# A change to a kernel

A Trainium2 kernel in raw Bass. Each change is traced through the code before it is run; then its result is given, and at the end why.

## The inputs

From the reference program:

~~~python
kernel_name = 'mk_gnn_resnorm_d2_gnn_r8_cd8d7b'
~~~

The reference program's inputs, by name, type and shape:

~~~text
x: float32 [1250, 1024]
src: int32 [40000]
dst: int32 [40000]
edge_type_2: int32 [40000]
L0_gnn_ln_weight: float32 [1024]
L0_gnn_W_rel: float32 [2, 1024, 286]
L0_gnn_W_root: float32 [1024, 286]
L0_gnn_conv_bias: float32 [286]
L0_gnn_wo_weight: float32 [286, 1024]
L1_gnn_ln_in_g: float32 [1024]
L1_gnn_ln_in_b: float32 [1024]
L1_gnn_W1: float32 [1024, 512]
L1_gnn_b1: float32 [512]
L1_gnn_W2: float32 [512, 256]
L1_gnn_b2: float32 [256]
L1_gnn_layer_Wa: float32 [3, 256, 256]
L1_gnn_layer_ba: float32 [3, 256]
L1_gnn_layer_Wb: float32 [3, 256, 256]
L1_gnn_layer_bb: float32 [3, 256]
L1_gnn_layer_ng: float32 [3, 256]
L1_gnn_layer_nb: float32 [3, 256]
L1_gnn_Wd1: float32 [256, 512]
L1_gnn_bd1: float32 [512]
L1_gnn_Wd2: float32 [512, 1024]
L1_gnn_bd2: float32 [1024]
L1_gnn_out_g: float32 [1024]
L1_gnn_out_b: float32 [1024]
~~~

## The kernel

This version passes the check below. Parts that the changes do not touch are left out, as marked.

~~~python
from contextlib import ExitStack
import concourse.bass as bass
from concourse import mybir
ALU = mybir.AluOpType
ACT = mybir.ActivationFunctionType
AX = mybir.AxisListType
F32 = mybir.dt.float32
F16 = mybir.dt.float16
BF16 = mybir.dt.bfloat16
I32 = mybir.dt.int32
N, D, E = 1250, 1024, 40000
P = 125
T = N // P
KD = D // 128
R, F = 2, 286
FW = 3 * F
FB = [128, 128, F - 256]
J = 4
G = E // (P * J)
GP = G + 4
W = 32
NW = -(-N // W)
C = T * W
ND = N + W
H1, HB, L = 512, 256, 3
K1, K2 = H1 // 128, HB // 128
FAR = 4096
UG = G // T
CH = [(0, 500), (500, 500), (1000, 250)]
EPS0, EPS = 1e-6, 1e-5
def graph_kernel(nc, x, src, dst, typ, ln_w, w_rel, w_root, conv_b, wo, g_in, b_in, w1, b1, w2, b2,
                 wa, ba, wb, bb, ng, nb, wd1, bd1, wd2, bd2, g_out, b_out, out):
    with ExitStack() as ctx:
# ... lines 34 to 36 left out
        def size(shape, dt):
            n = 2 if dt in (F16, BF16) else 4
            for k in shape[1:]:
                n *= k
            return -(-n // 32) * 32
        def stack(base, items):
            got = []
            for name, shape, dt in items:
                got.append(at(base, name, shape, dt))
                base += size(shape, dt)
            return got, base
        (adj, ident, eps0, epsc, ones, xt, seln, zero, rc), base = stack(top[0], [
            ("adj", [P, R, T, ND], F32), ("ident", [128, 128], F32), ("eps0", [P, 1], F32),
            ("epsc", [P, 1], F32), ("ones", [P, 1], F32), ("xt", [P, D], F32), ("seln", [1, 2], I32), ("zero", [P, 1], F32), ("rc", [P, 2, 2], F32)])
# ... lines 51 to 58 left out
        p1 = base
# ... lines 60 to 66 left out
             ("small1", [P, 8], F32)])
        (x1, wo_s, cb_b, ybuf, yT, mv, small2, st2), end2 = stack(p1, [
            ("x1", [P, T, D], F32), ("wo_s", [128, 3, D], F32), ("cb_b", [P, F], F32),
            ("ybuf", [P, 5, F], F32), ("yT", [128, 3, P], F32), ("mv", [P, T, 2], F32),
            ("small2", [P, 2, T + 2], F32), ("st2", [P, 2, 6], F32)])
        adj1 = top[0] + size([P, T, ND], F32)
        adj1_end = top[0] + size([P, R, T, ND], F32)
        (w1_s, w2_s, xh, hT, r1T, zT), end3 = stack(adj1, [
# ... lines 75 to 77 left out
        (wd1_s, wd2_s, dT, h3T), end5 = stack(adj1, [
            ("wd1_s", [128, K2, H1], F32), ("wd2_s", [128, K1, D], F32),
            ("dT", [128, K1, 2 * P], F32), ("h3T", [128, K2, 2 * P], F32)])
        (h, wa_s, wb_s, rT, bb_b, ng_b, nb_b), end4 = stack(y_base, [
            ("h", [P, T, HB], F32), ("wa_s", [128, K2, HB], F32), ("wb_s", [128, K2, HB], F32),
            ("rT", [128, K2, N], F32), ("bb_b", [P, L, HB], F32), ("ng_b", [P, L, HB], F32),
            ("nb_b", [P, L, HB], F32)])
        (b2_b, g_c, b_c, b1_c, ba_c, bd1_c, zt, st4, small4, mv4), end4b = stack(max(end1, end2), [
            ("b2_b", [P, HB], F32), ("g_c", [128, KD], F32), ("b_c", [128, KD], F32),
            ("b1_c", [128, K1], F32), ("ba_c", [128, K2], F32), ("bd1_c", [128, K1], F32),
            ("zt", [P, 4, HB], F32), ("st4", [P, 2, 6], F32), ("small4", [P, 8], F32), ("mv4", [P, 2, 2], F32)])
        assert end4 <= p1, (end4, p1)
        assert end4b <= nc.sbuf_usable_end, (end1, end2, end4b)
        (bd2_b, go_b, bo_b, ot), end5b = stack(p1 + size([P, T, D], F32), [
            ("bd2_b", [P, D], F32), ("go_b", [P, D], F32), ("bo_b", [P, D], F32), ("ot", [P, D], F32)])
        (ot2, ot3), end5c = stack(end5, [("ot2", [P, D], F32), ("ot3", [P, D], F32)])
        assert end5b <= end4b - size([P, HB], F32)
        pb = ctx.enter_context(nc.psum_tensor("banks", [128, 8, 512], F32))
        def sem(name):
            return ctx.enter_context(nc.semaphore(name))
# ... lines 98 to 101 left out
        def spread(a):
            return a.rearrange("(o d) -> o d", o=1).broadcast_to([P, a.shape[0]])
        x_t, out_t = tiled(x), tiled(out)
        consts_in, edges_in, x_in, w_in = sem("consts_in"), sem("edges_in"), sem("x_in"), sem("w_in")
        wo_in, w12_in, wab_in, wd_in, rows_in = (sem("wo_in"), sem("w12_in"), sem("wab_in"),
                                                 sem("wd_in"), sem("rows_in"))
# ... lines 108 to 111 left out
        xn_sq, xn_sd, xn_rstd, xn_ready = sem("xn_sq"), sem("xn_sd"), sem("xn_rstd"), sem("xn_ready")
        xnT_ps, xnT_copied, proj_mm, y_copied = (sem("xnT_ps"), sem("xnT_copied"), sem("proj_mm"),
                                                 sem("y_copied"))
# ... lines 115 to 120 left out
        adj_sum, adj_self, yT_ps, yT_copied, wo_mm, res_done, res_stats, res_mv = (
            sem(n) for n in ("adj_sum", "adj_self", "yT_ps", "yT_copied", "wo_mm", "res_done",
                             "res_stats", "res_mv"))
        ln1_sd, ln1_rstd, ln1_shift, x1_ready, x1_stats, x1_mv, ln2_sd, ln2_rstd, ln2_shift = (
            sem(n) for n in ("ln1_sd", "ln1_rstd", "ln1_shift", "x1_ready", "x1_stats", "x1_mv",
                             "ln2_sd", "ln2_rstd", "ln2_shift"))
        xh_ready, xhT_ps, hT_lo, hT_hi, r1_mm, r1_done, h_mm, h_done = (
            sem(n) for n in ("xh_ready", "xhT_ps", "hT_lo", "hT_hi", "r1_mm", "r1_done", "h_mm",
                             "h_done"))
        z_mm, z_lo, z_hi, wa_mm, r_lo, r_hi, wb_mm, z_b, z_stats, z_mv, z_sd, z_rstd = (
            sem(n) for n in ("z_mm", "z_lo", "z_hi", "wa_mm", "r_lo", "r_hi", "wb_mm", "z_b",
                             "z_stats", "z_mv", "z_sd", "z_rstd"))
        z_norm, z_gain, z_bias = sem("z_norm"), sem("z_gain"), sem("z_bias")
        h3T_ps, h3T_done, d1_mm, d1_done, d2_mm, xb_done, o_sum, o_stats, o_mv, o_sd, o_rstd = (
            sem(n) for n in ("h3T_ps", "h3T_done", "d1_mm", "d1_done", "d2_mm", "xb_done", "o_sum",
                             "o_stats", "o_mv", "o_sd", "o_rstd"))
        o_norm, o_gain, o_bias, o_res, f_stats, f_mv, f_sd, f_rstd, f_done, out_done = (
            sem(n) for n in ("o_norm", "o_gain", "o_bias", "o_res", "f_stats", "f_mv", "f_sd",
                             "f_rstd", "f_done", "out_done"))
        def window(b):
            return pb[0:P, 2 * b:2 * b + 2, 0:C].rearrange("p r (b w) -> p r b w", w=W)
        def wait_apart(eng, s, value):
            eng.wait_ge(s, 1)
            eng.wait_ge(s, value)
        block = ctx.enter_context(nc.Block())
        @block.sync
        def _(sp):
# ... lines 148 to 163 left out
            with sp.Fori(1, T) as t:
                sp.wait_ge(xn_ready, t)
                sp.dma_start(xt[:], x_t[bass.ds(t, 1)].rearrange("o p d -> (o p) d")).then_inc(x_in, 16)
            sp.wait_ge(xn_ready, T)
            sp.dma_start(xt[:], x_t[0]).then_inc(x_in, 16)
            sp.wait_ge(adj_done, 1)
            sp.wait_ge(proj_mm, 1 + T)
            sp.dma_start(wo_s[:, 0:2, :], wo[0:256].rearrange("(k p) d -> p k d", p=128)).then_inc(wo_in, 16)
            sp.dma_start(wo_s[0:FB[2], 2, :], wo[256:F]).then_inc(wo_in, 16)
            sp.dma_start(cb_b[:], spread(conv_b)).then_inc(wo_in, 16)
# ... lines 174 to 194 left out
                    sp.dma_start(wd2_s[:], wd2.rearrange("(k p) f -> p k f", p=128)).then_inc(wd_in, 16)
                    for a, d in ((bd2_b, bd2), (go_b, g_out), (bo_b, b_out)):
                        sp.dma_start(a[:], spread(d)).then_inc(wd_in, 16)
            with sp.Fori(0, T) as t:
                sp.wait_ge(f_done, 1 + t + 1)
                sp.dma_start(out_t[bass.ds(t, 1)].rearrange("o p d -> (o p) d"), ot[:]).then_inc(out_done, 16)
            sp.wait_ge(out_done, 16 + 16 * T)
        @block.gpsimd
        def _(pool):
# ... lines 204 to 209 left out
            pool.iota(iota_c[:], [[1, R * C]], base=0, channel_multiplier=0,
                      allow_small_or_imprecise_dtypes=True).then_inc(iotas, 1)
            pool.memset(adj[:, 0], 0.0).then_inc(adj_zero, 1)
            pool.wait_ge(ln2_shift, 1)
            pool.wait_ge(adj_sum, T)
            for t in range(T):
                if t >= 2:
                    pool.wait_ge(xhT_ps, 2 * t - 2)
                pool.tensor_scalar(xh[:, t % 2], x1[:, t], small2[:, 0, t:t + 1], small2[:, 1, t:t + 1],
                                   ALU.mult, ALU.add).then_inc(xh_ready, 1)
            pool.wait_ge(wd_in, 80)
            with pool.Fori(0, T) as t:
                a = x1[:, bass.ds(t, 1)].rearrange("p o d -> p (o d)")
                pool.wait_ge(o_sum, 1 + t)
                pool.tensor_tensor(ot2[:], a, bd2_b[:], ALU.add).then_inc(xb_done, 1)
        @block.scalar
        def _(act):
            for s in (xnT_copied, y_copied, hT_lo, r1_done, d1_done,):
# ... lines 228 to 231 left out
            def root_norm(t):
                act.wait_ge(x_in, (t + 1) * 16)
                act.activation(xn[:], xt[:], ACT.Square, accum_out=small1[:, 0:1]).then_inc(xn_sq, 1)
                act.wait_ge(xn_sq, t + 1)
                act.activation(small1[:, 1:2], small1[:, 0:1], ACT.Sqrt, bias=eps0[:, 0:1],
                               scale=1.0 / D).then_inc(xn_sd, 1)
                act.wait_ge(xn_rstd, t + 1)
                act.activation(xn[:], xt[:], ACT.Copy, scale=small1[:, 2:3]).then_inc(xn_ready, 1)
            def tile_of_1(t, last):
                for q in range(2):
                    act.wait_ge(xnT_ps, t * 2 + q + 1)
                    if q == 0:
                        act.wait_ge(proj_mm, 1 + t)
                    for i in range(4):
                        k = 4 * q + i
                        ins = act.activation(xnT[:, k], pb[:, 7, i * P:(i + 1) * P], ACT.Copy,
                                             scale=lnw[:, k:k + 1])
                    ins.then_inc(xnT_copied, 1)
                if not last:
                    root_norm(t + 1)
                wait_apart(act, proj_mm, 1 + t + 1)
                yt = y[:, bass.ds(t, 1)].rearrange("p o f -> p (o f)")
                act.copy(yt[:, 0:F], pb[0:P, 4, 0:F])
                act.copy(yt[:, F:2 * F], pb[0:P, 5, 0:F])
                act.copy(yt[:, 2 * F + 1:3 * F + 1], pb[0:P, 6, 0:F]).then_inc(y_copied, 1)
            act.wait_ge(consts_in, 16 * 6)
            root_norm(0)
            act.wait_ge(codes_ready, 1)
            with act.Fori(0, T - 1) as t:
                tile_of_1(t, False)
            tile_of_1(T - 1, True)
            def elu_parts_of(t):
                act.wait_ge(neg_part, t + 1)
                act.activation(ybuf[:, 2], ybuf[:, 1], ACT.Exp)
                act.activation(ybuf[:, 3], ybuf[:, 0], ACT.Relu).then_inc(elu_parts, 1)
            def turned(t):
                act.wait_ge(yT_ps, t + 1)
                act.wait_ge(wo_mm, 1 + t)
                act.copy(yT[:, 0:2].rearrange("p k n -> p (k n)"), pb[:, 4, 0:2 * P])
                act.copy(yT[0:FB[2], 2], pb[0:FB[2], 4, 2 * P:3 * P]).then_inc(yT_copied, 1)
            elu_parts_of(0)
            with act.Fori(0, T - 1) as t:
                turned(t)
                elu_parts_of(t + 1)
            turned(T - 1)
            act.wait_ge(res_mv, T)
            act.activation(small2[:, 0, 0:T], mv[:, :, 1], ACT.Sqrt, bias=epsc[:, 0:1]).then_inc(ln1_sd, 1)
            act.wait_ge(ln1_shift, 1)
            for t in range(T):
                act.activation(x1[:, t], x1[:, t], ACT.Identity, scale=small2[:, 0, t:t + 1],
                               bias=small2[:, 1, t:t + 1]).then_inc(x1_ready, 1)
            act.wait_ge(x1_mv, T)
            act.activation(small2[:, 0, 0:T], mv[:, :, 1], ACT.Sqrt, bias=epsc[:, 0:1]).then_inc(ln2_sd, 1)
            act.wait_ge(adj_sum, T)
            with act.Fori(0, T // 2) as c:
                act.wait_ge(r1_mm, 1 + c * K1)
# ... lines 288 to 298 left out
            def layer(i):
                act.wait_ge(z_mm, i + 1)
                for c, (c0, n) in enumerate(CH):
                    act.copy(zT[:, 0, c0:c0 + n], pb[:, c, 0:n]).then_inc(z_lo, 1)
                for c, (c0, n) in enumerate(CH):
                    act.wait_ge(wa_mm, i * 6 + 2 * c + 1)
                    act.activation(rT[:, 0, c0:c0 + n], pb[:, c, 0:n], ACT.Relu,
                                   bias=ba_c[:, 0:1]).then_inc(r_lo, 1)
                for t in range(T):
                    act.wait_ge(z_mv, i * T + t + 1)
                    act.activation(small4[:, 2 + t % 2:3 + t % 2], mv4[:, t % 2, 1:2], ACT.Sqrt,
                                   bias=epsc[:, 0:1]).then_inc(z_sd, 1)
            with act.Fori(0, L) as i:
                layer(i)
            def out_norm(t):
                act.wait_ge(o_mv, t + 1)
                act.activation(small4[:, 4:5], mv4[:, 0, 1:2], ACT.Sqrt, bias=epsc[:, 0:1]).then_inc(o_sd, 1)
                act.wait_ge(f_mv, t + 1)
                act.activation(small4[:, 5:6], mv4[:, 1, 1:2], ACT.Sqrt, bias=epsc[:, 0:1]).then_inc(f_sd, 1)
            with act.Fori(0, T // 2) as c:
                act.wait_ge(d1_mm, 1 + c * K1)
                for u in range(2):
# ... lines 321 to 325 left out
                for f in range(K1):
                    act.wait_ge(d1_mm, 1 + c * K1 + f + 1)
                    act.activation(dT[:, f], pb[:, 1 + f % 2, 0:2 * P],
                                   ACT.Relu, bias=bd1_c[:, f:f + 1]).then_inc(d1_done, 1)
                for u in range(2):
                    out_norm(c * 2 + u)
        @block.tensor
        def _(pe):
            for s in (proj_mm, wo_mm, r1_mm, h_mm, d1_mm, d2_mm,):
# ... lines 335 to 343 left out
            def count(b):
                for j in range(J):
                    for r in range(R):
                        ins = pe.matmul(pb[0:P, 2 * b + r, 0:C], oh_low[:, b, j], oh_code[:, b, j, r * C:(r + 1) * C],
                                        start=(j == 0), stop=(j == J - 1))
                return ins
            pe.wait_ge(codes_ready, 1)
            pe.wait_ge(w_in, 48)
            share = {2: [0, 1], 3: [2], 4: [3, 4], 5: [5], 6: [6], 7: [7]}
            with pe.Fori(0, T) as t:
                for u in range(UG):
                    pe.wait_ge(onehots, t * UG + u + 1)
                    pe.wait_ge(counts_free, t * UG + u + 1)
                    count(u % 2).then_inc(counts_mm, 1)
                    if u < 2:
                        if u == 0:
                            pe.wait_ge(xn_ready, t + 1)
                        pe.wait_ge(xnT_copied, 1 + t * 2 + u)
                        for i in range(4):
                            k = 4 * u + i
                            ins = pe.transpose(pb[:, 7, i * P:(i + 1) * P], xn[:, k * 128:(k + 1) * 128],
                                               ident[0:P, 0:P])
                        ins.then_inc(xnT_ps, 1)
                    for k in share.get(u, ()):
                        if k == 0:
                            pe.wait_ge(y_copied, 1 + t)
                        if k % 4 == 0:
                            pe.wait_ge(xnT_copied, 1 + t * 2 + k // 4 + 1)
                        for n in range(3):
                            ins = pe.matmul(pb[0:P, 4 + n, 0:F], xnT[:, k], w_all[:, k, n * F:(n + 1) * F],
                                            start=(k == 0), stop=(k == KD - 1))
                        if k == KD - 1:
                            ins.then_inc(proj_mm, 1)
            far = pe.value_load(seln[0:1, 0:1], min_val=0, max_val=1)
            with pe.If(far > 0):
                with pe.Fori(0, NW * G) as i:
                    pe.wait_ge(s_onehots, i + 1)
                    count(0).then_inc(s_counts_mm, 1)
            def project(t):
                pe.wait_ge(elu_done, t + 1)
                f0 = 0
                for i, n in enumerate(FB):
                    ins = pe.transpose(pb[0:n, 4, i * P:(i + 1) * P], ybuf[:, 4, f0:f0 + n], ident[0:P, 0:P])
                    f0 += n
                ins.then_inc(yT_ps, 1)
                pe.wait_ge(yT_copied, t + 1)
                if t > 0:
                    pe.wait_ge(res_done, t)
                for q in range(2):
                    for i, n in enumerate(FB):
                        ins = pe.matmul(pb[0:P, 5 + q], yT[0:n, i], wo_s[0:n, i, q * 512:(q + 1) * 512],
                                        start=(i == 0), stop=(i == 2))
                ins.then_inc(wo_mm, 1)
# ... lines 397 to 409 left out
                if t > 0:
                    project(t - 1)
            project(T - 1)
            pe.wait_ge(w12_in, 32)
            with pe.Fori(0, T // 2) as c:
                for u in range(2):
                    pe.wait_ge(xh_ready, c * 2 + u + 1)
                    pe.wait_ge(hT_lo, 1 + c * 2)
                    pe.wait_ge(hT_hi, 1 + c * 2)
                    for q in range(2):
                        for i in range(4):
                            k = 4 * q + i
                            ins = pe.transpose(pb[:, 2 * u + q, i * P:(i + 1) * P],
                                               xh[:, u, k * 128:(k + 1) * 128], ident[0:P, 0:P])
                        ins.then_inc(xhT_ps, 1)
                pe.wait_ge(hT_lo, 1 + c * 2 + 2)
                pe.wait_ge(hT_hi, 1 + c * 2 + 2)
                pe.wait_ge(r1_done, 1 + c * K1)
                for f in range(K1):
                    if f >= 2:
                        pe.wait_ge(r1_done, 1 + c * K1 + f - 1)
                    for k in range(KD):
                        ins = pe.matmul(pb[:, 4 + f % 2, 0:2 * P],
                                        w1_s[:, k, f * 128:(f + 1) * 128], hT[:, k],
                                        start=(k == 0), stop=(k == KD - 1))
                    ins.then_inc(r1_mm, 1)
                pe.wait_ge(r1_done, 1 + c * K1 + K1)
                pe.wait_ge(h_done, 1 + c * 2)
                for u in range(2):
                    for k in range(K1):
                        ins = pe.matmul(pb[0:P, 6 + u, 0:HB], r1T[:, k, u * P:(u + 1) * P], w2_s[:, k],
                                        start=(k == 0), stop=(k == K1 - 1))
                    ins.then_inc(h_mm, 1)
            def aggregate(s):
                for f in range(K2):
                    for c, (c0, n) in enumerate(CH):
                        ins = pe.matmul(pb[:, 3 * f + c, 0:n], h[:, s, f * 128:(f + 1) * 128],
# ... lines 447 to 512 left out
                    ins.then_inc(d2_mm, 1)
        @block.vector
        def _(dve):
            for s in (hT_hi, h_done, z_b, o_sum, f_done,):
                dve.sem_inc(s, 1)
            dve.memset(eps0[:], EPS0).then_inc(small_set, 1)
            dve.memset(epsc[:], EPS).then_inc(small_set, 1)
# ... lines 520 to 575 left out
            def tile_of_1(t, last):
                base = nc.values_load_multi_w_load_instructions(
                    mini[0:1, bass.ds(t * UG, UG)], engines=[mybir.EngineType.DVE], min_val=0, max_val=N - 1)[1]
                for u in range(UG):
                    if u == 4 and not last:
                        dve.wait_ge(xn_sd, t + 2)
                        dve.reciprocal(small1[:, 2:3], small1[:, 1:2]).then_inc(xn_rstd, 1)
                    g = t * UG + u
                    dve.wait_ge(counts_mm, g + 1)
                    dve.wait_ge(counts_free, g + 2)
                    place = adj[:, :, :, bass.ds(base[u], W)]
                    dve.tensor_tensor(place, place, window(u % 2), ALU.add).then_inc(counts_free, 1)
                    build(g + 2, u % 2, low_of, code_of).then_inc(onehots, 1)
# ... lines 589 to 637 left out
            def residual(t):
                dve.wait_ge(wo_mm, 1 + t + 1)
                dve.wait_ge(x_in, 16 * (T + t + 1))
                dve.scalar_tensor_tensor(x1[:, t], xt[:], 2.0, pb[0:P, 5:7].rearrange("p a b -> p (a b)"),
                                         ALU.mult, ALU.add).then_inc(res_done, 1)
                dve.wait_ge(res_done, t + 1)
                dve.bn_stats(st2[:, 0], x1[:, t, 0:512])
                dve.bn_stats(st2[:, 1], x1[:, t, 512:D]).then_inc(res_stats, 1)
                dve.wait_ge(res_stats, t + 1)
                dve.bn_aggr(mv[:, t], st2[:].rearrange("p a b -> p (a b)")).then_inc(res_mv, 1)
                dve.wait_ge(res_mv, t + 1)
            for t in range(T):
                relations(t, t % 2, t == 0)
                if t > 0:
                    residual(t - 1)
            residual(T - 1)
            def shift(sd, rstd, done):
                dve.wait_ge(sd, 1)
                dve.reciprocal(small2[:, 0, 0:T], small2[:, 0, 0:T]).then_inc(rstd, 1)
                dve.wait_ge(rstd, 1)
                dve.scalar_tensor_tensor(small2[:, 1, 0:T], mv[:, :, 0], -1.0, small2[:, 0, 0:T],
                                         ALU.mult, ALU.mult).then_inc(done, 1)
            shift(ln1_sd, ln1_rstd, ln1_shift)
            dve.wait_ge(ln1_shift, 1)
            for t in range(T):
                dve.wait_ge(x1_ready, t + 1)
                dve.bn_stats(st2[:, 0], x1[:, t, 0:512])
                dve.bn_stats(st2[:, 1], x1[:, t, 512:D]).then_inc(x1_stats, 1)
                dve.wait_ge(x1_stats, t + 1)
                dve.bn_aggr(mv[:, t], st2[:].rearrange("p a b -> p (a b)")).then_inc(x1_mv, 1)
                dve.wait_ge(x1_mv, t + 1)
            shift(ln2_sd, ln2_rstd, ln2_shift)
            with dve.Fori(0, T // 2) as c:
                dve.wait_ge(r1_mm, 1 + c * K1)
                for u in range(2):
# ... lines 673 to 682 left out
            def row(a, i):
                return a[:, bass.ds(i, 1)].rearrange("p o d -> p (o d)")
            def layer(i):
# ... lines 686 to 700 left out
                    dve.bn_aggr(mv4[:, t % 2], st4[:, t % 2]).then_inc(z_mv, 1)
                def update(t):
                    v = i * T + t + 1
                    dve.wait_ge(z_sd, v)
                    dve.reciprocal(small4[:, t % 2:t % 2 + 1], small4[:, 2 + t % 2:3 + t % 2]).then_inc(z_rstd, 1)
                    dve.wait_ge(z_rstd, v)
                    dve.tensor_scalar(zt[:, 2], zt[:, t % 2], mv4[:, t % 2, 0:1], small4[:, t % 2:t % 2 + 1],
                                      ALU.subtract, ALU.mult).then_inc(z_norm, 1)
                    dve.wait_ge(z_norm, v)
                    dve.tensor_tensor(zt[:, 3], zt[:, 2], row(ng_b, i), ALU.mult).then_inc(z_gain, 1)
                    dve.wait_ge(z_gain, v)
                    dve.tensor_tensor(zt[:, 3], zt[:, 3], row(nb_b, i), ALU.add).then_inc(z_bias, 1)
                    dve.wait_ge(z_bias, v)
                    dve.scalar_tensor_tensor(h[:, t], zt[:, 3], 0.0, h[:, t], ALU.max, ALU.add).then_inc(h_done, 1)
                stats(0)
                for t in range(T):
                    if t + 1 < T:
                        stats(t + 1)
                    update(t)
            with dve.Fori(0, L) as i:
                layer(i)
            def chain(ins, s, t):
                ins.then_inc(s, 1)
                wait_apart(dve, s, t + 1)
            def stats_of(a, m, s_stats, s_mv, t):
                dve.bn_stats(st2[:, 0], a[:, 0:512])
                chain(dve.bn_stats(st2[:, 1], a[:, 512:D]), s_stats, t)
                dve.bn_aggr(mv4[:, m], st2[:].rearrange("p a b -> p (a b)")).then_inc(s_mv, 1)
            with dve.Fori(0, T // 2) as c:
                for u in range(2):
                    t = c * 2 + u
                    dve.wait_ge(d2_mm, 1 + t + 1)
                    dve.wait_ge(xb_done, t + 1)
                    dve.wait_ge(f_done, 1 + t)
                    chain(dve.tensor_tensor(ot3[:], pb[0:P, 3 + 2 * u:5 + 2 * u].rearrange("p a b -> p (a b)"), ot2[:],
                                            ALU.add), o_sum, t + 1)
                    stats_of(ot3, 0, o_stats, o_mv, t)
                    dve.wait_ge(o_sd, t + 1)
                    chain(dve.reciprocal(small4[:, 6:7], small4[:, 4:5]), o_rstd, t)
                    chain(dve.tensor_scalar(ot3[:], ot3[:], mv4[:, 0, 0:1], small4[:, 6:7], ALU.subtract, ALU.mult), o_norm, t)
                    chain(dve.tensor_tensor(ot3[:], ot3[:], go_b[:], ALU.mult), o_gain, t)
                    chain(dve.tensor_tensor(ot3[:], ot3[:], bo_b[:], ALU.add), o_bias, t)
                    chain(dve.tensor_tensor(ot3[:], ot3[:], x1[:, bass.ds(t, 1)].rearrange("p o d -> p (o d)"), ALU.add), o_res, t)
                    stats_of(ot3, 1, f_stats, f_mv, t)
                    dve.wait_ge(f_sd, t + 1)
                    chain(dve.reciprocal(small4[:, 7:8], small4[:, 5:6]), f_rstd, t)
                    dve.wait_ge(out_done, 16 + t * 16)
                    dve.tensor_scalar(ot[:], ot3[:], mv4[:, 1, 0:1], small4[:, 7:8], ALU.subtract,
                                      ALU.mult).then_inc(f_done, 1)
_INS = ['x', 'src', 'dst', 'edge_type_2', 'L0_gnn_ln_weight', 'L0_gnn_W_rel', 'L0_gnn_W_root',
        'L0_gnn_conv_bias', 'L0_gnn_wo_weight', 'L1_gnn_ln_in_g', 'L1_gnn_ln_in_b', 'L1_gnn_W1',
# ... lines 752 to 754 left out
def kernel(**inputs):
# ... lines 756 to 761 left out
    for name in _INS:
        a = _np.ascontiguousarray(inputs[name])
        arrays[f"in_{name}"] = a
        args.append(nc.dram_tensor(f"in_{name}", a.shape, _mybir.dt.from_np(a.dtype), kind="ExternalInput").ap())
    out = nc.dram_tensor("out_x", (N, D), F32, kind="ExternalOutput").ap()
# ... lines 767 to 770 left out
~~~

## The check

Each version is built for the chip and then run in the instruction-level simulator with its race detector on. The run must end, and the outputs must be finite and agree with the reference within bounds. A version can fail by a data race, a semaphore race, a deadlock, NaN or inf, wrong values, a read of memory that it has not written, or a refusal by the build. The simulator fills memory that was never written with NaN and refuses most reads of bytes that still belong to an earlier tile.

## Change 1, to the kernel above

~~~diff
--- before.py
+++ after.py
@@ -67,8 +67,8 @@
              ("small1", [P, 8], F32)])
         (x1, wo_s, cb_b, ybuf, yT, mv, small2, st2), end2 = stack(p1, [
             ("x1", [P, T, D], F32), ("wo_s", [128, 3, D], F32), ("cb_b", [P, F], F32),
-            ("ybuf", [P, 5, F], F32), ("yT", [128, 3, P], F32), ("mv", [P, T, 2], F32),
-            ("small2", [P, 2, T + 2], F32), ("st2", [P, 2, 6], F32)])
+            ("ybuf", [P, 5, F], F32), ("yT", [128, 3, P], F32), ("mv", [P, T, 4], F32),
+            ("small2", [P, 4, T + 2], F32), ("st2", [P, 2, 6], F32)])
         adj1 = top[0] + size([P, T, ND], F32)
         adj1_end = top[0] + size([P, R, T, ND], F32)
         (w1_s, w2_s, xh, hT, r1T, zT), end3 = stack(adj1, [
@@ -82,16 +82,20 @@
             ("h", [P, T, HB], F32), ("wa_s", [128, K2, HB], F32), ("wb_s", [128, K2, HB], F32),
             ("rT", [128, K2, N], F32), ("bb_b", [P, L, HB], F32), ("ng_b", [P, L, HB], F32),
             ("nb_b", [P, L, HB], F32)])
-        (b2_b, g_c, b_c, b1_c, ba_c, bd1_c, zt, st4, small4, mv4), end4b = stack(max(end1, end2), [
+        (b2_b, g_c, b_c, b1_c, ba_c, bd1_c, zt, st4, small4, mv4, mv5), end4b = stack(max(end1, end2), [
             ("b2_b", [P, HB], F32), ("g_c", [128, KD], F32), ("b_c", [128, KD], F32),
             ("b1_c", [128, K1], F32), ("ba_c", [128, K2], F32), ("bd1_c", [128, K1], F32),
-            ("zt", [P, 4, HB], F32), ("st4", [P, 2, 6], F32), ("small4", [P, 8], F32), ("mv4", [P, 2, 2], F32)])
+            ("zt", [P, 5, HB], F32), ("st4", [P, 2, 6], F32), ("small4", [P, 8], F32), ("mv4", [P, 2, 2], F32),
+            ("mv5", [P, 2, 2], F32)])
         assert end4 <= p1, (end4, p1)
         assert end4b <= nc.sbuf_usable_end, (end1, end2, end4b)
-        (bd2_b, go_b, bo_b, ot), end5b = stack(p1 + size([P, T, D], F32), [
-            ("bd2_b", [P, D], F32), ("go_b", [P, D], F32), ("bo_b", [P, D], F32), ("ot", [P, D], F32)])
-        (ot2, ot3), end5c = stack(end5, [("ot2", [P, D], F32), ("ot3", [P, D], F32)])
-        assert end5b <= end4b - size([P, HB], F32)
+        (bd2_b, go_b, bo_b, ot, sd5, rs5, st5), end5b = stack(p1 + size([P, T, D], F32), [
+            ("bd2_b", [P, D], F32), ("go_b", [P, D], F32), ("bo_b", [P, D], F32), ("ot", [P, 2, D], F32),
+            ("sd5", [P, 2, 2], F32), ("rs5", [P, 2, 2], F32), ("st5", [P, 2, 2, 6], F32)])
+        (x_bd, x_bo, s5), end5c = stack(end5, [("x_bd", [P, 2, D], F32), ("x_bo", [P, 2, D], F32),
+                                               ("s5", [P, 2, D], F32)])
+        assert end5c <= adj1_end
+        assert end5b <= max(end1, end2)
         pb = ctx.enter_context(nc.psum_tensor("banks", [128, 8, 512], F32))
         def sem(name):
             return ctx.enter_context(nc.semaphore(name))
@@ -134,9 +138,9 @@
         h3T_ps, h3T_done, d1_mm, d1_done, d2_mm, xb_done, o_sum, o_stats, o_mv, o_sd, o_rstd = (
             sem(n) for n in ("h3T_ps", "h3T_done", "d1_mm", "d1_done", "d2_mm", "xb_done", "o_sum",
                              "o_stats", "o_mv", "o_sd", "o_rstd"))
-        o_norm, o_gain, o_bias, o_res, f_stats, f_mv, f_sd, f_rstd, f_done, out_done = (
+        o_norm, o_gain, o_bias, o_res, f_stats, f_mv, f_sd, f_rstd, f_done, out_done, xo_done = (
             sem(n) for n in ("o_norm", "o_gain", "o_bias", "o_res", "f_stats", "f_mv", "f_sd",
-                             "f_rstd", "f_done", "out_done"))
+                             "f_rstd", "f_done", "out_done", "xo_done"))
         def window(b):
             return pb[0:P, 2 * b:2 * b + 2, 0:C].rearrange("p r (b w) -> p r b w", w=W)
         def wait_apart(eng, s, value):
@@ -167,7 +171,7 @@
             sp.wait_ge(xn_ready, T)
             sp.dma_start(xt[:], x_t[0]).then_inc(x_in, 16)
             sp.wait_ge(adj_done, 1)
-            sp.wait_ge(proj_mm, 1 + T)
+            sp.wait_ge(proj_mm, 1 + 2 * T)
             sp.dma_start(wo_s[:, 0:2, :], wo[0:256].rearrange("(k p) d -> p k d", p=128)).then_inc(wo_in, 16)
             sp.dma_start(wo_s[0:FB[2], 2, :], wo[256:F]).then_inc(wo_in, 16)
             sp.dma_start(cb_b[:], spread(conv_b)).then_inc(wo_in, 16)
@@ -195,9 +199,11 @@
                     sp.dma_start(wd2_s[:], wd2.rearrange("(k p) f -> p k f", p=128)).then_inc(wd_in, 16)
                     for a, d in ((bd2_b, bd2), (go_b, g_out), (bo_b, b_out)):
                         sp.dma_start(a[:], spread(d)).then_inc(wd_in, 16)
-            with sp.Fori(0, T) as t:
-                sp.wait_ge(f_done, 1 + t + 1)
-                sp.dma_start(out_t[bass.ds(t, 1)].rearrange("o p d -> (o p) d"), ot[:]).then_inc(out_done, 16)
+            with sp.Fori(0, T // 2) as c:
+                for u in range(2):
+                    sp.wait_ge(f_done, 1 + c * 2 + u + 1)
+                    sp.dma_start(out_t[bass.ds(c * 2 + u, 1)].rearrange("o p d -> (o p) d"),
+                                 ot[:, u]).then_inc(out_done, 16)
             sp.wait_ge(out_done, 16 + 16 * T)
         @block.gpsimd
         def _(pool):
@@ -210,18 +216,25 @@
             pool.iota(iota_c[:], [[1, R * C]], base=0, channel_multiplier=0,
                       allow_small_or_imprecise_dtypes=True).then_inc(iotas, 1)
             pool.memset(adj[:, 0], 0.0).then_inc(adj_zero, 1)
-            pool.wait_ge(ln2_shift, 1)
             pool.wait_ge(adj_sum, T)
             for t in range(T):
+                pool.wait_ge(ln2_shift, t + 1)
                 if t >= 2:
                     pool.wait_ge(xhT_ps, 2 * t - 2)
-                pool.tensor_scalar(xh[:, t % 2], x1[:, t], small2[:, 0, t:t + 1], small2[:, 1, t:t + 1],
+                pool.tensor_scalar(xh[:, t % 2], x1[:, t], small2[:, 2, t:t + 1], small2[:, 3, t:t + 1],
                                    ALU.mult, ALU.add).then_inc(xh_ready, 1)
             pool.wait_ge(wd_in, 80)
-            with pool.Fori(0, T) as t:
-                a = x1[:, bass.ds(t, 1)].rearrange("p o d -> p (o d)")
-                pool.wait_ge(o_sum, 1 + t)
-                pool.tensor_tensor(ot2[:], a, bd2_b[:], ALU.add).then_inc(xb_done, 1)
+            pool.wait_ge(wa_mm, L * 2 * len(CH))
+            with pool.Fori(0, T // 2) as c:
+                a = x1[:, bass.ds(c * 2, 2)]
+                pool.wait_ge(o_sum, 1 + c * 2)
+                for u in range(2):
+                    ins = pool.tensor_tensor(x_bd[:, u], a[:, u], bd2_b[:], ALU.add)
+                ins.then_inc(xb_done, 1)
+                pool.wait_ge(o_res, 1 + c)
+                for u in range(2):
+                    ins = pool.tensor_tensor(x_bo[:, u], a[:, u], bo_b[:], ALU.add)
+                ins.then_inc(xo_done, 1)
         @block.scalar
         def _(act):
             for s in (xnT_copied, y_copied, hT_lo, r1_done, d1_done,):
@@ -237,19 +250,22 @@
                                scale=1.0 / D).then_inc(xn_sd, 1)
                 act.wait_ge(xn_rstd, t + 1)
                 act.activation(xn[:], xt[:], ACT.Copy, scale=small1[:, 2:3]).then_inc(xn_ready, 1)
+            def weigh(q):
+                for i in range(4):
+                    k = 4 * q + i
+                    ins = act.activation(xnT[:, k], pb[:, 7, i * P:(i + 1) * P], ACT.Copy,
+                                         scale=lnw[:, k:k + 1])
+                ins.then_inc(xnT_copied, 1)
             def tile_of_1(t, last):
-                for q in range(2):
-                    act.wait_ge(xnT_ps, t * 2 + q + 1)
-                    if q == 0:
-                        act.wait_ge(proj_mm, 1 + t)
-                    for i in range(4):
-                        k = 4 * q + i
-                        ins = act.activation(xnT[:, k], pb[:, 7, i * P:(i + 1) * P], ACT.Copy,
-                                             scale=lnw[:, k:k + 1])
-                    ins.then_inc(xnT_copied, 1)
+                act.wait_ge(xnT_ps, t * 2 + 2)
+                act.wait_ge(proj_mm, 1 + t * 2)
+                weigh(1)
                 if not last:
                     root_norm(t + 1)
-                wait_apart(act, proj_mm, 1 + t + 1)
+                    act.wait_ge(xnT_ps, t * 2 + 3)
+                    act.wait_ge(proj_mm, 1 + t * 2 + 1)
+                    weigh(0)
+                wait_apart(act, proj_mm, 1 + t * 2 + 2)
                 yt = y[:, bass.ds(t, 1)].rearrange("p o f -> p (o f)")
                 act.copy(yt[:, 0:F], pb[0:P, 4, 0:F])
                 act.copy(yt[:, F:2 * F], pb[0:P, 5, 0:F])
@@ -257,6 +273,8 @@
             act.wait_ge(consts_in, 16 * 6)
             root_norm(0)
             act.wait_ge(codes_ready, 1)
+            act.wait_ge(xnT_ps, 1)
+            weigh(0)
             with act.Fori(0, T - 1) as t:
                 tile_of_1(t, False)
             tile_of_1(T - 1, True)
@@ -269,19 +287,22 @@
                 act.wait_ge(wo_mm, 1 + t)
                 act.copy(yT[:, 0:2].rearrange("p k n -> p (k n)"), pb[:, 4, 0:2 * P])
                 act.copy(yT[0:FB[2], 2], pb[0:FB[2], 4, 2 * P:3 * P]).then_inc(yT_copied, 1)
-            elu_parts_of(0)
-            with act.Fori(0, T - 1) as t:
-                turned(t)
-                elu_parts_of(t + 1)
-            turned(T - 1)
-            act.wait_ge(res_mv, T)
-            act.activation(small2[:, 0, 0:T], mv[:, :, 1], ACT.Sqrt, bias=epsc[:, 0:1]).then_inc(ln1_sd, 1)
-            act.wait_ge(ln1_shift, 1)
-            for t in range(T):
+            def first_norm(t):
+                act.wait_ge(res_mv, t + 1)
+                act.activation(small2[:, 0, t:t + 1], mv[:, t, 1:2], ACT.Sqrt, bias=epsc[:, 0:1]).then_inc(ln1_sd, 1)
+                act.wait_ge(ln1_shift, t + 1)
                 act.activation(x1[:, t], x1[:, t], ACT.Identity, scale=small2[:, 0, t:t + 1],
                                bias=small2[:, 1, t:t + 1]).then_inc(x1_ready, 1)
-            act.wait_ge(x1_mv, T)
-            act.activation(small2[:, 0, 0:T], mv[:, :, 1], ACT.Sqrt, bias=epsc[:, 0:1]).then_inc(ln2_sd, 1)
+            def second_sd(t):
+                act.wait_ge(x1_mv, t + 1)
+                act.activation(small2[:, 2, t:t + 1], mv[:, t, 3:4], ACT.Sqrt, bias=epsc[:, 0:1]).then_inc(ln2_sd, 1)
+            elu_parts_of(0)
+            for t in range(1, T + 1):
+                turned(t - 1)
+                if t < T:
+                    elu_parts_of(t)
+                first_norm(t - 1)
+                second_sd(t - 1)
             act.wait_ge(adj_sum, T)
             with act.Fori(0, T // 2) as c:
                 act.wait_ge(r1_mm, 1 + c * K1)
@@ -310,11 +331,6 @@
                                    bias=epsc[:, 0:1]).then_inc(z_sd, 1)
             with act.Fori(0, L) as i:
                 layer(i)
-            def out_norm(t):
-                act.wait_ge(o_mv, t + 1)
-                act.activation(small4[:, 4:5], mv4[:, 0, 1:2], ACT.Sqrt, bias=epsc[:, 0:1]).then_inc(o_sd, 1)
-                act.wait_ge(f_mv, t + 1)
-                act.activation(small4[:, 5:6], mv4[:, 1, 1:2], ACT.Sqrt, bias=epsc[:, 0:1]).then_inc(f_sd, 1)
             with act.Fori(0, T // 2) as c:
                 act.wait_ge(d1_mm, 1 + c * K1)
                 for u in range(2):
@@ -327,8 +343,10 @@
                     act.wait_ge(d1_mm, 1 + c * K1 + f + 1)
                     act.activation(dT[:, f], pb[:, 1 + f % 2, 0:2 * P],
                                    ACT.Relu, bias=bd1_c[:, f:f + 1]).then_inc(d1_done, 1)
-                for u in range(2):
-                    out_norm(c * 2 + u)
+                act.wait_ge(o_mv, c + 1)
+                act.activation(sd5[:, 0], mv4[:, :, 1], ACT.Sqrt, bias=epsc[:, 0:1]).then_inc(o_sd, 1)
+                act.wait_ge(f_mv, c + 1)
+                act.activation(sd5[:, 1], mv5[:, :, 1], ACT.Sqrt, bias=epsc[:, 0:1]).then_inc(f_sd, 1)
         @block.tensor
         def _(pe):
             for s in (proj_mm, wo_mm, r1_mm, h_mm, d1_mm, d2_mm,):
@@ -349,31 +367,35 @@
                 return ins
             pe.wait_ge(codes_ready, 1)
             pe.wait_ge(w_in, 48)
-            share = {2: [0, 1], 3: [2], 4: [3, 4], 5: [5], 6: [6], 7: [7]}
-            with pe.Fori(0, T) as t:
+            def turn(q):
+                for i in range(4):
+                    k = 4 * q + i
+                    ins = pe.transpose(pb[:, 7, i * P:(i + 1) * P], xn[:, k * 128:(k + 1) * 128], ident[0:P, 0:P])
+                ins.then_inc(xnT_ps, 1)
+            def tile_of_1(t, last):
                 for u in range(UG):
                     pe.wait_ge(onehots, t * UG + u + 1)
                     pe.wait_ge(counts_free, t * UG + u + 1)
                     count(u % 2).then_inc(counts_mm, 1)
-                    if u < 2:
-                        if u == 0:
-                            pe.wait_ge(xn_ready, t + 1)
-                        pe.wait_ge(xnT_copied, 1 + t * 2 + u)
-                        for i in range(4):
-                            k = 4 * u + i
-                            ins = pe.transpose(pb[:, 7, i * P:(i + 1) * P], xn[:, k * 128:(k + 1) * 128],
-                                               ident[0:P, 0:P])
-                        ins.then_inc(xnT_ps, 1)
-                    for k in share.get(u, ()):
-                        if k == 0:
-                            pe.wait_ge(y_copied, 1 + t)
-                        if k % 4 == 0:
-                            pe.wait_ge(xnT_copied, 1 + t * 2 + k // 4 + 1)
-                        for n in range(3):
-                            ins = pe.matmul(pb[0:P, 4 + n, 0:F], xnT[:, k], w_all[:, k, n * F:(n + 1) * F],
-                                            start=(k == 0), stop=(k == KD - 1))
-                        if k == KD - 1:
-                            ins.then_inc(proj_mm, 1)
+                    if u == 0:
+                        pe.wait_ge(xnT_copied, 1 + t * 2 + 1)
+                        turn(1)
+                        pe.wait_ge(y_copied, 1 + t)
+                    if u == 4:
+                        pe.wait_ge(xnT_copied, 1 + t * 2 + 2)
+                        if not last:
+                            pe.wait_ge(xn_ready, t + 2)
+                            turn(0)
+                    for n in range(3):
+                        ins = pe.matmul(pb[0:P, 4 + n, 0:F], xnT[:, u], w_all[:, u, n * F:(n + 1) * F],
+                                        start=(u == 0), stop=(u == KD - 1))
+                    if u in (3, KD - 1):
+                        ins.then_inc(proj_mm, 1)
+            pe.wait_ge(xn_ready, 1)
+            turn(0)
+            with pe.Fori(0, T - 1) as t:
+                tile_of_1(t, False)
+            tile_of_1(T - 1, True)
             far = pe.value_load(seln[0:1, 0:1], min_val=0, max_val=1)
             with pe.If(far > 0):
                 with pe.Fori(0, NW * G) as i:
@@ -410,18 +432,16 @@
                 if t > 0:
                     project(t - 1)
             project(T - 1)
-            pe.wait_ge(w12_in, 32)
-            with pe.Fori(0, T // 2) as c:
+            def turn_chunk(c):
                 for u in range(2):
                     pe.wait_ge(xh_ready, c * 2 + u + 1)
-                    pe.wait_ge(hT_lo, 1 + c * 2)
-                    pe.wait_ge(hT_hi, 1 + c * 2)
                     for q in range(2):
                         for i in range(4):
                             k = 4 * q + i
                             ins = pe.transpose(pb[:, 2 * u + q, i * P:(i + 1) * P],
                                                xh[:, u, k * 128:(k + 1) * 128], ident[0:P, 0:P])
                         ins.then_inc(xhT_ps, 1)
+            def chunk_of_3(c, last):
                 pe.wait_ge(hT_lo, 1 + c * 2 + 2)
                 pe.wait_ge(hT_hi, 1 + c * 2 + 2)
                 pe.wait_ge(r1_done, 1 + c * K1)
@@ -429,10 +449,11 @@
                     if f >= 2:
                         pe.wait_ge(r1_done, 1 + c * K1 + f - 1)
                     for k in range(KD):
-                        ins = pe.matmul(pb[:, 4 + f % 2, 0:2 * P],
-                                        w1_s[:, k, f * 128:(f + 1) * 128], hT[:, k],
+                        ins = pe.matmul(pb[:, 4 + f % 2, 0:2 * P], w1_s[:, k, f * 128:(f + 1) * 128], hT[:, k],
                                         start=(k == 0), stop=(k == KD - 1))
                     ins.then_inc(r1_mm, 1)
+                if not last:
+                    turn_chunk(c + 1)
                 pe.wait_ge(r1_done, 1 + c * K1 + K1)
                 pe.wait_ge(h_done, 1 + c * 2)
                 for u in range(2):
@@ -440,6 +461,11 @@
                         ins = pe.matmul(pb[0:P, 6 + u, 0:HB], r1T[:, k, u * P:(u + 1) * P], w2_s[:, k],
                                         start=(k == 0), stop=(k == K1 - 1))
                     ins.then_inc(h_mm, 1)
+            turn_chunk(0)
+            pe.wait_ge(w12_in, 32)
+            with pe.Fori(0, T // 2 - 1) as c:
+                chunk_of_3(c, False)
+            chunk_of_3(T // 2 - 1, True)
             def aggregate(s):
                 for f in range(K2):
                     for c, (c0, n) in enumerate(CH):
@@ -513,7 +539,7 @@
                     ins.then_inc(d2_mm, 1)
         @block.vector
         def _(dve):
-            for s in (hT_hi, h_done, z_b, o_sum, f_done,):
+            for s in (hT_hi, h_done, z_b, o_sum, o_res, f_done):
                 dve.sem_inc(s, 1)
             dve.memset(eps0[:], EPS0).then_inc(small_set, 1)
             dve.memset(epsc[:], EPS).then_inc(small_set, 1)
@@ -577,7 +603,7 @@
                 base = nc.values_load_multi_w_load_instructions(
                     mini[0:1, bass.ds(t * UG, UG)], engines=[mybir.EngineType.DVE], min_val=0, max_val=N - 1)[1]
                 for u in range(UG):
-                    if u == 4 and not last:
+                    if u == 2 and not last:
                         dve.wait_ge(xn_sd, t + 2)
                         dve.reciprocal(small1[:, 2:3], small1[:, 1:2]).then_inc(xn_rstd, 1)
                     g = t * UG + u
@@ -644,29 +670,30 @@
                 dve.bn_stats(st2[:, 0], x1[:, t, 0:512])
                 dve.bn_stats(st2[:, 1], x1[:, t, 512:D]).then_inc(res_stats, 1)
                 dve.wait_ge(res_stats, t + 1)
-                dve.bn_aggr(mv[:, t], st2[:].rearrange("p a b -> p (a b)")).then_inc(res_mv, 1)
+                dve.bn_aggr(mv[:, t, 0:2], st2[:].rearrange("p a b -> p (a b)")).then_inc(res_mv, 1)
                 dve.wait_ge(res_mv, t + 1)
+            def shift(t, m, r, sd, rstd, done):
+                dve.wait_ge(sd, t + 1)
+                dve.reciprocal(small2[:, r, t:t + 1], small2[:, r, t:t + 1]).then_inc(rstd, 1)
+                dve.wait_ge(rstd, t + 1)
+                dve.scalar_tensor_tensor(small2[:, r + 1, t:t + 1], mv[:, t, m:m + 1], -1.0, small2[:, r, t:t + 1],
+                                         ALU.mult, ALU.mult).then_inc(done, 1)
+            def norms(t):
+                shift(t, 0, 0, ln1_sd, ln1_rstd, ln1_shift)
+                dve.wait_ge(x1_ready, t + 1)
+                dve.bn_stats(st2[:, 0], x1[:, t, 0:512])
+                dve.bn_stats(st2[:, 1], x1[:, t, 512:D]).then_inc(x1_stats, 1)
+                dve.wait_ge(x1_stats, t + 1)
+                dve.bn_aggr(mv[:, t, 2:4], st2[:].rearrange("p a b -> p (a b)")).then_inc(x1_mv, 1)
+                dve.wait_ge(x1_mv, t + 1)
+                shift(t, 2, 2, ln2_sd, ln2_rstd, ln2_shift)
             for t in range(T):
                 relations(t, t % 2, t == 0)
                 if t > 0:
                     residual(t - 1)
+                    norms(t - 1)
             residual(T - 1)
-            def shift(sd, rstd, done):
-                dve.wait_ge(sd, 1)
-                dve.reciprocal(small2[:, 0, 0:T], small2[:, 0, 0:T]).then_inc(rstd, 1)
-                dve.wait_ge(rstd, 1)
-                dve.scalar_tensor_tensor(small2[:, 1, 0:T], mv[:, :, 0], -1.0, small2[:, 0, 0:T],
-                                         ALU.mult, ALU.mult).then_inc(done, 1)
-            shift(ln1_sd, ln1_rstd, ln1_shift)
-            dve.wait_ge(ln1_shift, 1)
-            for t in range(T):
-                dve.wait_ge(x1_ready, t + 1)
-                dve.bn_stats(st2[:, 0], x1[:, t, 0:512])
-                dve.bn_stats(st2[:, 1], x1[:, t, 512:D]).then_inc(x1_stats, 1)
-                dve.wait_ge(x1_stats, t + 1)
-                dve.bn_aggr(mv[:, t], st2[:].rearrange("p a b -> p (a b)")).then_inc(x1_mv, 1)
-                dve.wait_ge(x1_mv, t + 1)
-            shift(ln2_sd, ln2_rstd, ln2_shift)
+            norms(T - 1)
             with dve.Fori(0, T // 2) as c:
                 dve.wait_ge(r1_mm, 1 + c * K1)
                 for u in range(2):
@@ -701,15 +728,15 @@
                     dve.bn_aggr(mv4[:, t % 2], st4[:, t % 2]).then_inc(z_mv, 1)
                 def update(t):
                     v = i * T + t + 1
+                    dve.wait_ge(z_mv, v)
+                    dve.scalar_tensor_tensor(zt[:, 2 + 2 * (t % 2)], zt[:, t % 2], mv4[:, t % 2, 0:1], row(ng_b, i),
+                                             ALU.subtract, ALU.mult).then_inc(z_gain, 1)
                     dve.wait_ge(z_sd, v)
                     dve.reciprocal(small4[:, t % 2:t % 2 + 1], small4[:, 2 + t % 2:3 + t % 2]).then_inc(z_rstd, 1)
                     dve.wait_ge(z_rstd, v)
-                    dve.tensor_scalar(zt[:, 2], zt[:, t % 2], mv4[:, t % 2, 0:1], small4[:, t % 2:t % 2 + 1],
-                                      ALU.subtract, ALU.mult).then_inc(z_norm, 1)
-                    dve.wait_ge(z_norm, v)
-                    dve.tensor_tensor(zt[:, 3], zt[:, 2], row(ng_b, i), ALU.mult).then_inc(z_gain, 1)
                     dve.wait_ge(z_gain, v)
-                    dve.tensor_tensor(zt[:, 3], zt[:, 3], row(nb_b, i), ALU.add).then_inc(z_bias, 1)
+                    dve.scalar_tensor_tensor(zt[:, 3], zt[:, 2 + 2 * (t % 2)], small4[:, t % 2:t % 2 + 1], row(nb_b, i),
+                                             ALU.mult, ALU.add).then_inc(z_bias, 1)
                     dve.wait_ge(z_bias, v)
                     dve.scalar_tensor_tensor(h[:, t], zt[:, 3], 0.0, h[:, t], ALU.max, ALU.add).then_inc(h_done, 1)
                 stats(0)
@@ -719,33 +746,44 @@
                     update(t)
             with dve.Fori(0, L) as i:
                 layer(i)
-            def chain(ins, s, t):
-                ins.then_inc(s, 1)
-                wait_apart(dve, s, t + 1)
-            def stats_of(a, m, s_stats, s_mv, t):
-                dve.bn_stats(st2[:, 0], a[:, 0:512])
-                chain(dve.bn_stats(st2[:, 1], a[:, 512:D]), s_stats, t)
-                dve.bn_aggr(mv4[:, m], st2[:].rearrange("p a b -> p (a b)")).then_inc(s_mv, 1)
+            def stats_of(c, s_stats, m, s_mv):
+                for u in range(2):
+                    dve.bn_stats(st5[:, u, 0], s5[:, u, 0:512])
+                    dve.bn_stats(st5[:, u, 1], s5[:, u, 512:D]).then_inc(s_stats, 1)
+                wait_apart(dve, s_stats, c * 2 + 2)
+                for u in range(2):
+                    ins = dve.bn_aggr(m[:, u], st5[:, u].rearrange("p a b -> p (a b)"))
+                ins.then_inc(s_mv, 1)
             with dve.Fori(0, T // 2) as c:
-                for u in range(2):
-                    t = c * 2 + u
-                    dve.wait_ge(d2_mm, 1 + t + 1)
-                    dve.wait_ge(xb_done, t + 1)
-                    dve.wait_ge(f_done, 1 + t)
-                    chain(dve.tensor_tensor(ot3[:], pb[0:P, 3 + 2 * u:5 + 2 * u].rearrange("p a b -> p (a b)"), ot2[:],
-                                            ALU.add), o_sum, t + 1)
-                    stats_of(ot3, 0, o_stats, o_mv, t)
-                    dve.wait_ge(o_sd, t + 1)
-                    chain(dve.reciprocal(small4[:, 6:7], small4[:, 4:5]), o_rstd, t)
-                    chain(dve.tensor_scalar(ot3[:], ot3[:], mv4[:, 0, 0:1], small4[:, 6:7], ALU.subtract, ALU.mult), o_norm, t)
-                    chain(dve.tensor_tensor(ot3[:], ot3[:], go_b[:], ALU.mult), o_gain, t)
-                    chain(dve.tensor_tensor(ot3[:], ot3[:], bo_b[:], ALU.add), o_bias, t)
-                    chain(dve.tensor_tensor(ot3[:], ot3[:], x1[:, bass.ds(t, 1)].rearrange("p o d -> p (o d)"), ALU.add), o_res, t)
-                    stats_of(ot3, 1, f_stats, f_mv, t)
-                    dve.wait_ge(f_sd, t + 1)
-                    chain(dve.reciprocal(small4[:, 7:8], small4[:, 5:6]), f_rstd, t)
-                    dve.wait_ge(out_done, 16 + t * 16)
-                    dve.tensor_scalar(ot[:], ot3[:], mv4[:, 1, 0:1], small4[:, 7:8], ALU.subtract,
+                dve.wait_ge(xb_done, c + 1)
+                dve.wait_ge(f_done, 1 + c * 2)
+                for u in range(2):
+                    dve.wait_ge(d2_mm, 1 + c * 2 + u + 1)
+                    dve.tensor_tensor(s5[:, u], pb[0:P, 3 + 2 * u:5 + 2 * u].rearrange("p a b -> p (a b)"),
+                                      x_bd[:, u], ALU.add).then_inc(o_sum, 1)
+                dve.wait_ge(o_sum, 1 + c * 2 + 2)
+                stats_of(c, o_stats, mv4, o_mv)
+                dve.wait_ge(o_mv, c + 1)
+                for u in range(2):
+                    dve.scalar_tensor_tensor(s5[:, u], s5[:, u], mv4[:, u, 0:1], go_b[:], ALU.subtract,
+                                             ALU.mult).then_inc(o_gain, 1)
+                dve.wait_ge(o_sd, c + 1)
+                dve.reciprocal(rs5[:, 0], sd5[:, 0]).then_inc(o_rstd, 1)
+                dve.wait_ge(o_rstd, c + 1)
+                dve.wait_ge(xo_done, c + 1)
+                dve.wait_ge(o_gain, c * 2 + 2)
+                for u in range(2):
+                    ins = dve.scalar_tensor_tensor(s5[:, u], s5[:, u], rs5[:, 0, u:u + 1], x_bo[:, u], ALU.mult,
+                                                   ALU.add)
+                ins.then_inc(o_res, 1)
+                dve.wait_ge(o_res, 1 + c + 1)
+                stats_of(c, f_stats, mv5, f_mv)
+                dve.wait_ge(f_sd, c + 1)
+                dve.reciprocal(rs5[:, 1], sd5[:, 1]).then_inc(f_rstd, 1)
+                dve.wait_ge(f_rstd, c + 1)
+                for u in range(2):
+                    dve.wait_ge(out_done, 16 + (c * 2) * 16)
+                    dve.tensor_scalar(ot[:, u], s5[:, u], mv5[:, u, 0:1], rs5[:, 1, u:u + 1], ALU.subtract,
                                       ALU.mult).then_inc(f_done, 1)
 _INS = ['x', 'src', 'dst', 'edge_type_2', 'L0_gnn_ln_weight', 'L0_gnn_W_rel', 'L0_gnn_W_root',
         'L0_gnn_conv_bias', 'L0_gnn_wo_weight', 'L1_gnn_ln_in_g', 'L1_gnn_ln_in_b', 'L1_gnn_W1',
~~~

### Trace

1. Hunks in order.
   - `mv` grows to [P,T,4] and `small2` to [P,4,T+2].
   - `zt` gets a fifth row, and `mv5` is new. `ot` is doubled; `sd5`, `rs5`, `st5`, `x_bd`, `x_bo`, `s5` are new; two asserts replace one.
   - `xo_done` is added, and the SP wait on `proj_mm` becomes 1+2T. The SP output loop goes in pairs.
   - GpSimd waits `ln2_shift` per tile and builds `x_bd`/`x_bo` in pairs.
   - ACT gets `weigh`, `first_norm`, `second_sd` and batched final square roots.
   - PE splits transposes in bank 7 with two `proj_mm` increments per tile, and phase 3 turns a chunk ahead in banks 0-3.
   - DVE starts `o_res` at 1, moves the reciprocal to u=2, and gets `norms`, a fused `update` and a paired final stage.

2. Space after `x1`. `bd2_b`, `go_b`, `bo_b` take 12288 bytes, `ot` 8192, `sd5` 32, `rs5` 32, `st5` 96: 20640. Under end2: 12288+1152+5728+1504+160+192+64 = 21088. The assert holds, and `mv` starts at 20672, beyond the overlay.

3. Space in adj1. `wd1_s` 4096, `wd2_s` 16384, `dT` 4000, `h3T` 2016 give 26496; three 8192-byte buffers give 51072. The region is 102560-51296 = 51264, so it fits by 192. `end4b` grows by at most 160+1024+32 = 1216 bytes; lines 51 to 66 are left out, so its total cannot be formed.

4. Phase 1, does `xnT_copied` stay in step? It starts at 1, and the first `weigh(0)` makes 2. PE at t=0, u=0 waits 2, issues `turn(1)`, and `xnT_ps` becomes 2. ACT waits 2 and `proj_mm` 1, then `weigh(1)` makes 3. PE at u=4 waits 3, then `xn_ready` 2, then `turn(0)`. ACT waits `xnT_ps` 3 and `proj_mm` 2 (raised at u=3), then overwrites k 0-3, whose readers are finished. At t=9, u=4 PE waits 21; the total is 2+9*2+1 = 21. Bank 7 is never rewritten before its copy.

5. Can the u=2 reciprocal close a cycle? At tile t DVE waits `xn_sd` t+2. ACT needs `xnT_ps` 2t+2 from PE's u=0, `proj_mm` 1+2t from the previous tile, and `x_in`. None needs DVE beyond u=1 of this tile. `root_norm(t+1)` overwrites `xn` only after `turn(1)` completed. No cycle.

6. `proj_mm`: 1 plus 2 per tile gives 21 at the end. ACT's y copy waits 2t+3 and SP waits 21. Banks 4-6 restart after `y_copied` 1+t. These counts agree.

7. Relation phase. For t=1, ACT runs `turned(0)`, `elu_parts_of(1)`, `first_norm(0)`, `second_sd(0)`; DVE runs `relations(1)`, `residual(0)`, `norms(0)`. The part DVE needs inside `relations(1)` comes from ACT before `first_norm` blocks. Then `res_mv` 1, `ln1_sd` 1, `ln1_shift` 1, `x1_ready` 1, `x1_mv` 1, `ln2_sd` 1, `ln2_shift` 1 alternate. The last trip runs the same chain with value 10. `st2` is reused only after `res_mv` or `x1_mv` waits. Columns 0:2 and 2:4 of `mv`, and rows 0/1 and 2/3 of `small2`, keep the two norms apart.

8. GpSimd formerly waited until every tile was normed. Could it now write `xh` in adj1 while PE reads adjacency? It still waits `adj_sum` T. The lines raising `adj_sum` are in the left-out part of `relations`; ACT's printed wait before its next phase uses that same value. No printed line shows a PE read after it.

9. Phase 3, PE drops `hT_lo`/`hT_hi` before transposes. `turn_chunk(c+1)` runs after the chunk waited both at 2c+3, so banks 0-3 are copied out. For chunk 0, PE has passed `elu_done` 10 in `project(9)`. Banks 4-6, read by `residual(9)`, are rewritten only after `hT_hi` 3, which DVE raises after `norms(9)`. `xh` slot reuse: t=2 waits `xhT_ps` 2, t=9 waits 16, exactly the transposes of tile t-2. `xh_ready` of tile 2c+2 needs only 4c+2, reached earlier, so turning ahead cannot deadlock. Some copy lines are left out.

10. `update`: gain first, then `rstd` and bias, is algebraically the same layer norm. `zt` rows 2 and 4 alternate; their reads end by the `z_bias` wait. `z_mv`, `z_rstd`, `z_gain` all carry v. `stats(t+1)` reuses `mv4` after `z_gain` and `z_sd` of t-1 were waited. No printed wait on `z_norm` remains.

11. Do `x_bo` and `s5` overwrite `zT` too soon? GpSimd waits `wa_mm` 3*2*3 = 18, matching ACT's six per layer. PE's wa matmuls are the last readers of `zT`, and earlier PE readers precede them. DVE writes `s5` after `xb_done`, thus after that wait. `go_b` is covered by GpSimd's `wd_in` 80 through `xb_done`.

12. Final stage, c=0: `o_sum` 1 lets x_bd go, `xb_done` 1; two sums make `o_sum` 3; `o_mv` 1, `o_sd` 1. `o_res` starts at 1, so x_bo goes and `xo_done` is 1; `o_res` becomes 2; `f_mv` 1, `f_sd` 1; `f_done` 3. c=1 repeats with `o_sum` 3, `o_res` 2, `f_done` 3. c=4 ends with `f_done` 11, and SP waits reach 11. Refilling `x_bd` waits for both sums; refilling `x_bo` waits for `o_res`. The value (s-mean)*g*rstd + (x1+b) is unchanged in meaning.

13. Two output DMAs share `out_done`. DVE waits 16+32c when only 2c DMAs have been issued, so the full count is required and no partial sum from later DMAs can satisfy it; the Trainium skill says only the full increment means landed. The `ot` slots are safe.

14. Operands: GpSimd touches only SBUF; the sum has one PSUM input; pointer scalars are [P,1]; square-root shapes are [P,2] on both sides. GpSimd's pair of adds signals on the second: by the Trainium skill each core takes its share in order and completion needs all eight, so the first is covered.

15. Forecast: the counts and overlays close. The riskiest new access is GpSimd's early `xh` write, closed by `pool.wait_ge(adj_sum, T)` as far as printed lines show; next is the SBUF total. A pass is expected.

Verdict before the run: it passes the check (chance of passing: 82 in 100).

### Result

The version passed the check.

## Why change 1 passed

A near version failed with a data race:

~~~text
RaceCondition: Single-core race (core 0)
WRITE(zT_97) without proper synchronization with prior op WRITE(x_bo_128) which is Pool instruction #24, but this WRITE is only synchronized with Pool instructions through #20.
Prior Instruction I-298 :  PL TensorTensor out=[dt.float32@x_bo_128_set+1024:[[2048, 125], [1, 1024]]] in=[dt.float32@x1_84_set:R[Pool_tmp_292][[10240, 125], [1, 1024]], dt.float32@bo_b_122_set:[[1024, 125], [1, 1024]]] op=AluOpType.add  update:S[xo_done]++1
Current Instruction I-576 : ACT TensorCopy wait:S[z_mm]>=R[Activation_tmp_573] out=[dt.float32@zT_97_set:[[2500, 128], [1, 500]]] in=[dt.float32@banks_set:[[4096, 128], [1, 500]]]  update:S[z_lo]++1
~~~

From that version to this one:

~~~diff
--- before.py
+++ after.py
@@ -225,4 +225,5 @@
                                    ALU.mult, ALU.add).then_inc(xh_ready, 1)
             pool.wait_ge(wd_in, 80)
+            pool.wait_ge(wa_mm, L * 2 * len(CH))
             with pool.Fori(0, T // 2) as c:
                 a = x1[:, bass.ds(c * 2, 2)]
~~~

The easiest place to break was the storage shared by the final-stage buffers and `zT`. `x_bd`, `x_bo` and `s5` are stacked from `end5`, inside the `adj1` region that also holds `zT`. ACT writes `zT[:, 0]` in every layer, and `wa_mm` counts the matmuls that follow.

On GpSimd's first trip, `pool.wait_ge(o_sum, 1 + c * 2)` and `pool.wait_ge(o_res, 1 + c)` each ask for 1. DVE's opening `sem_inc` on both semaphores already gives that, so neither wait holds the adds back. `wd_in` says that the weights have landed, not that the last layer's wa matmuls are done.

The line that keeps it right is `pool.wait_ge(wa_mm, L * 2 * len(CH))`, which is 3*2*3 = 18. By ACT's and DVE's use of six counts per layer, it is reached only when the last layer's wa matmuls are done; the wb matmuls are not counted in it.

The near version differs by that line alone. Its message names the pair: I-298, Pool instruction #24, the add into `x_bo_128_set+1024` (u = 1), against I-576, ACT's copy into `zT_97`. ACT is ordered only through Pool #20. The four adds of one trip after #20 would end at #24, so #20 is likely the last `xh` op.

The rule is the message's: two writes to the same bytes need an order. The overlap comes from the stacks and the message; the shapes of the `zT` stack are left out.

On a chip. No chip run of this version is shown, and a pass in the simulator leaves that open.

The trace in hindsight. Step 11 decided it: it asked whether `x_bo` overwrites `zT` too soon and closed that with `wa_mm` 18, which is the near version's missing line.

Step 13 is false in "when only 2c DMAs have been issued": at u = 1, 2c+1 may be issued, since `f_done` has already risen for u = 0. It is harmless, because the same value 16+32c was already met at u = 0.

Step 9 is false in "Banks 4-6, read by `residual(9)`": `residual` reads `pb[0:P, 5:7]`, banks 5 and 6. Bank 4 is read by ACT's `turned(9)`, and PE has waited for that through `yT_copied` in `project(9)`, so the slip is harmless.

Step 15 ranks the `xh` write first; the near run shows the `x_bo` write as a real danger too.

Steps 8 and 9 rest partly on left-out lines. Step 11's claim that the wa matmuls are "the last readers" also does, as does the starting 16 of `out_done` in step 13. The pass settles the open SBUF total of step 3 and finds no race on `xh`, in the simulator only.

To carry over. When a new buffer overlays one used by an earlier phase, check the first trip of its writer: waits pre-satisfied by an opening `sem_inc` order nothing, so something else, such as a separate wait, must cover the old buffer's last use.
